# Moving the closing residual update of each token group (gain multiply, add, write to X) from the Vector engine to GpSimd

A Trainium2 kernel in raw Bass, reviewed for correctness before it was run.

## The reference

~~~python
import numpy as np
import jax
import jax.numpy as jnp
def _softmax(x, axis=-1):
    return jax.nn.softmax(x, axis=axis)
def _gelu(x):
    return jax.nn.gelu(x, approximate=True)
def _silu(x):
    return jax.nn.silu(x)
def _sigmoid(x):
    return jax.nn.sigmoid(x)
def _layernorm(x, axis=-1, eps=1e-05):
    m = jnp.mean(x, axis=axis, keepdims=True)
    v = jnp.var(x, axis=axis, keepdims=True)
    return (x - m) / jnp.sqrt(v + eps)
def _scatter_add(tgt, idx, src, axis=0):
    return tgt.at[idx].add(src)
def _segment_sum(src, seg, n):
    return jax.ops.segment_sum(src, seg, n)
kernel_name = 'mk_flamingo_gated_d2_seqx_r8_bc422d'
def setup_inputs(seed: int=0):
    np.random.seed(seed)
    _w = jnp.asarray
    def _rec_inputs():
        import jax
        import jax.numpy as jnp
        _rk = jax.random.key(seed)
        x = 7.22e-05 + 1 * jax.random.normal(jax.random.fold_in(_rk, 1), (16, 56, 128), jnp.float32)
        _lenS = 56 - jax.random.randint(jax.random.fold_in(_rk, 7), (16,), 0, max(1, 56 // 4) + 1, jnp.int32)
        _lenS2 = 1500 - jax.random.randint(jax.random.fold_in(_rk, 8), (16,), 0, max(1, 1500 // 4) + 1, jnp.int32)
        _ctx_1024P = jax.random.normal(jax.random.fold_in(_rk, 11), (16, 16, 128), jnp.float32)
        _ctx_1024c = jax.random.dirichlet(jax.random.fold_in(_rk, 511), 0.3 * jnp.ones((16,), jnp.float32), (16, 1500))
        _ctx_1024t = jnp.einsum('bsk,bkd->bsd', _ctx_1024c, _ctx_1024P)
        _ctx_1024t = _ctx_1024t * jax.lax.rsqrt(jnp.mean(jnp.square(_ctx_1024t)) + 1e-12) * 0.953939
        ctx_1024 = 4.13588e-05 + 0.999923 * (_ctx_1024t + 0.3 * jax.random.normal(jax.random.fold_in(_rk, 611), (16, 1500, 128), jnp.float32))
        _validS = jnp.arange(56)[None, :] < _lenS[:, None]
        _validS2 = jnp.arange(1500)[None, :] < _lenS2[:, None]
        _causal = jnp.tril(jnp.ones((56, 56), dtype=bool))
        mask_BxSxS2_ik1 = jnp.where(jnp.broadcast_to(_validS2[:, None, :], (16, 56, 1500)), 1, 0).astype(jnp.int32)
        _g = jax.random.normal(jax.random.fold_in(_rk, 9001), (2, 2), jnp.float32)
        _g = jnp.sign(_g) * jnp.maximum(jnp.abs(_g), 1.0) + (_g == 0) * 1.0
        g_xattn = _g[0]
        g_ffn = _g[1]
        return (x, ctx_1024, mask_BxSxS2_ik1, g_xattn, g_ffn)
    x, ctx_1024, mask_BxSxS2_ik1, g_xattn, g_ffn = _rec_inputs()
    def _L0_xattn_setup():
        import jax, jax.numpy as jnp
        import numpy as np
        D_MODEL = 128
        NUM_HEADS = 16
        HEAD_DIM = D_MODEL // NUM_HEADS
        B, S = (4, 256)
        key = jax.random.key(seed)
        ks = jax.random.split(key, 11)
        scale = 1.0 / np.sqrt(D_MODEL)
        return {'query': jax.random.normal(ks[0], (B, S, D_MODEL), jnp.float32), 'key': jax.random.normal(ks[1], (B, S, D_MODEL), jnp.float32), 'value': jax.random.normal(ks[2], (B, S, D_MODEL), jnp.float32), 'Wq': jax.random.normal(ks[3], (D_MODEL, D_MODEL), jnp.float32) * scale, 'bq': jnp.zeros((D_MODEL,), jnp.float32), 'Wk': jax.random.normal(ks[4], (D_MODEL, D_MODEL), jnp.float32) * scale, 'bk': jnp.zeros((D_MODEL,), jnp.float32), 'Wv': jax.random.normal(ks[5], (D_MODEL, D_MODEL), jnp.float32) * scale, 'bv': jnp.zeros((D_MODEL,), jnp.float32), 'Wo': jax.random.normal(ks[6], (D_MODEL, D_MODEL), jnp.float32) * scale, 'bo': jnp.zeros((D_MODEL,), jnp.float32)}
    _L0_xattn_all = _L0_xattn_setup()
    _L0_xattn_in = {k: v for k, v in _L0_xattn_all.items() if k in ('Wq', 'bq', 'Wk', 'bk', 'Wv', 'bv', 'Wo', 'bo')}
    del _L0_xattn_all
    def _L0_ffn_setup():
        import jax, jax.numpy as jnp
        import numpy as np
        TOP_K = 2
        key = jax.random.key(seed)
        ks = jax.random.split(key, 6)
        B, S, D, F, E = (2, 256, 128, 512, 8)
        sd = 1.0 / np.sqrt(D)
        sf = 1.0 / np.sqrt(F)
        return {'x': jax.random.normal(ks[0], (B, S, D), jnp.float32), 'gate_w': jax.random.normal(ks[1], (D, E), jnp.float32) * sd, 'w1': jax.random.normal(ks[2], (E, D, F), jnp.float32) * sd, 'b1': jax.random.normal(ks[3], (E, F), jnp.float32) * 0.01, 'w2': jax.random.normal(ks[4], (E, F, D), jnp.float32) * sf, 'b2': jax.random.normal(ks[5], (E, D), jnp.float32) * 0.01}
    _L0_ffn_all = _L0_ffn_setup()
    _L0_ffn_in = {k: v for k, v in _L0_ffn_all.items() if k in ('gate_w', 'w1', 'b1', 'w2', 'b2')}
    del _L0_ffn_all
    def _L1_xattn_setup():
        import jax, jax.numpy as jnp
        import numpy as np
        B, S, D, H = (2, 256, 128, 16)
        HD = D // H
        key = jax.random.key(seed)
        ks = jax.random.split(key, 12)
        s = 1.0 / np.sqrt(D)
        return {'query': jax.random.normal(ks[0], (B, S, D), jnp.float32), 'key': jax.random.normal(ks[1], (B, S, D), jnp.float32), 'value': jax.random.normal(ks[2], (B, S, D), jnp.float32), 'mask': jax.random.randint(ks[3], (B, S, S), 0, 2, jnp.int32), 'wq_kernel': jax.random.normal(ks[4], (D, D), jnp.float32) * s, 'wq_bias': jnp.zeros((D,), jnp.float32), 'wk_kernel': jax.random.normal(ks[5], (D, D), jnp.float32) * s, 'wk_bias': jnp.zeros((D,), jnp.float32), 'wv_kernel': jax.random.normal(ks[6], (D, D), jnp.float32) * s, 'wv_bias': jnp.zeros((D,), jnp.float32), 'wo_kernel': jax.random.normal(ks[7], (D, D), jnp.float32) * s, 'wo_bias': jnp.zeros((D,), jnp.float32)}
    _L1_xattn_all = _L1_xattn_setup()
    _L1_xattn_in = {k: v for k, v in _L1_xattn_all.items() if k in ('wq_kernel', 'wq_bias', 'wk_kernel', 'wk_bias', 'wv_kernel', 'wv_bias', 'wo_kernel', 'wo_bias')}
    del _L1_xattn_all
    def _L1_ffn_setup():
        import jax, jax.numpy as jnp
        import numpy as np
        B, S, D, E, H, K = (4, 256, 128, 8, 64, 2)
        key = jax.random.key(seed)
        ks = jax.random.split(key, 11)
        sc = 0.02
        return {'x': jax.random.normal(ks[0], (B, S, D), dtype=jnp.float32), 'gate_W': jax.random.normal(ks[1], (D, E), dtype=jnp.float32) * sc, 'W1': jax.random.normal(ks[2], (E, D, H), dtype=jnp.float32) * sc, 'b1': jnp.zeros((E, H), dtype=jnp.float32), 'W2': jax.random.normal(ks[3], (E, H, D), dtype=jnp.float32) * sc, 'b2': jnp.zeros((E, D), dtype=jnp.float32), 'Ws1': jax.random.normal(ks[4], (D, H), dtype=jnp.float32) * sc, 'bs1': jnp.zeros((H,), dtype=jnp.float32), 'Ws2': jax.random.normal(ks[5], (H, D), dtype=jnp.float32) * sc, 'bs2': jnp.zeros((D,), dtype=jnp.float32), 'route_scale': jnp.ones((), dtype=jnp.float32)}
    _L1_ffn_all = _L1_ffn_setup()
    _L1_ffn_in = {k: v for k, v in _L1_ffn_all.items() if k in ('gate_W', 'W1', 'b1', 'W2', 'b2', 'Ws1', 'bs1', 'Ws2', 'bs2', 'route_scale')}
    del _L1_ffn_all
    return {'x': x, 'ctx_1024': ctx_1024, 'mask_BxSxS2_ik1': mask_BxSxS2_ik1, 'g_xattn': g_xattn, 'g_ffn': g_ffn, 'L0_xattn_Wq': _L0_xattn_in['Wq'], 'L0_xattn_bq': _L0_xattn_in['bq'], 'L0_xattn_Wk': _L0_xattn_in['Wk'], 'L0_xattn_bk': _L0_xattn_in['bk'], 'L0_xattn_Wv': _L0_xattn_in['Wv'], 'L0_xattn_bv': _L0_xattn_in['bv'], 'L0_xattn_Wo': _L0_xattn_in['Wo'], 'L0_xattn_bo': _L0_xattn_in['bo'], 'L0_ffn_gate_w': _L0_ffn_in['gate_w'], 'L0_ffn_w1': _L0_ffn_in['w1'], 'L0_ffn_b1': _L0_ffn_in['b1'], 'L0_ffn_w2': _L0_ffn_in['w2'], 'L0_ffn_b2': _L0_ffn_in['b2'], 'L1_xattn_wq_kernel': _L1_xattn_in['wq_kernel'], 'L1_xattn_wq_bias': _L1_xattn_in['wq_bias'], 'L1_xattn_wk_kernel': _L1_xattn_in['wk_kernel'], 'L1_xattn_wk_bias': _L1_xattn_in['wk_bias'], 'L1_xattn_wv_kernel': _L1_xattn_in['wv_kernel'], 'L1_xattn_wv_bias': _L1_xattn_in['wv_bias'], 'L1_xattn_wo_kernel': _L1_xattn_in['wo_kernel'], 'L1_xattn_wo_bias': _L1_xattn_in['wo_bias'], 'L1_ffn_gate_W': _L1_ffn_in['gate_W'], 'L1_ffn_W1': _L1_ffn_in['W1'], 'L1_ffn_b1': _L1_ffn_in['b1'], 'L1_ffn_W2': _L1_ffn_in['W2'], 'L1_ffn_b2': _L1_ffn_in['b2'], 'L1_ffn_Ws1': _L1_ffn_in['Ws1'], 'L1_ffn_bs1': _L1_ffn_in['bs1'], 'L1_ffn_Ws2': _L1_ffn_in['Ws2'], 'L1_ffn_bs2': _L1_ffn_in['bs2'], 'L1_ffn_route_scale': _L1_ffn_in['route_scale']}
def reference(x, ctx_1024, mask_BxSxS2_ik1, g_xattn, g_ffn, L0_xattn_Wq, L0_xattn_bq, L0_xattn_Wk, L0_xattn_bk, L0_xattn_Wv, L0_xattn_bv, L0_xattn_Wo, L0_xattn_bo, L0_ffn_gate_w, L0_ffn_w1, L0_ffn_b1, L0_ffn_w2, L0_ffn_b2, L1_xattn_wq_kernel, L1_xattn_wq_bias, L1_xattn_wk_kernel, L1_xattn_wk_bias, L1_xattn_wv_kernel, L1_xattn_wv_bias, L1_xattn_wo_kernel, L1_xattn_wo_bias, L1_ffn_gate_W, L1_ffn_W1, L1_ffn_b1, L1_ffn_W2, L1_ffn_b2, L1_ffn_Ws1, L1_ffn_bs1, L1_ffn_Ws2, L1_ffn_bs2, L1_ffn_route_scale):
    import jax
    import jax.numpy as jnp
    def _L0_xattn_ref(query, key, value, Wq, bq, Wk, bk, Wv, bv, Wo, bo):
        import jax, jax.numpy as jnp
        import numpy as np
        D_MODEL = 128
        NUM_HEADS = 16
        HEAD_DIM = D_MODEL // NUM_HEADS
        B, S = (4, 256)
        b = query.shape[0]
        def split_heads(x):
            return x.reshape(b, -1, NUM_HEADS, HEAD_DIM).transpose(0, 2, 1, 3)
        q = split_heads(query @ Wq.T + bq)
        k = split_heads(key @ Wk.T + bk)
        v = split_heads(value @ Wv.T + bv)
        scores = jnp.einsum('bhqd,bhkd->bhqk', q, k) / np.sqrt(HEAD_DIM)
        weights = jax.nn.softmax(scores, axis=-1)
        out = jnp.einsum('bhqk,bhkd->bhqd', weights, v)
        out = out.transpose(0, 2, 1, 3).reshape(b, -1, D_MODEL)
        return out @ Wo.T + bo
    def _L0_ffn_ref(x, gate_w, w1, b1, w2, b2):
        import jax, jax.numpy as jnp
        import numpy as np
        TOP_K = 2
        B, S, D = x.shape
        T = B * S
        xf = x.reshape(T, D)
        gate_scores = jax.nn.softmax(xf @ gate_w, axis=-1)
        topk_scores, topk_idx = jax.lax.top_k(gate_scores, TOP_K)
        topk_scores = topk_scores / jnp.sum(topk_scores, axis=-1, keepdims=True)
        h = jax.nn.gelu(jnp.einsum('td,edf->etf', xf, w1) + b1[:, None, :], approximate=False)
        y = jnp.einsum('etf,efd->etd', h, w2) + b2[:, None, :]
        tok = jnp.arange(T)
        y_sel = y[topk_idx.T, tok[None, :]]
        out = jnp.einsum('kt,ktd->td', topk_scores.T, y_sel)
        return out.reshape(B, S, D)
    def _L1_xattn_ref(query, key, value, mask, wq_kernel, wq_bias, wk_kernel, wk_bias, wv_kernel, wv_bias, wo_kernel, wo_bias):
        import jax, jax.numpy as jnp
        import numpy as np
        B, S, D, H = (2, 256, 128, 16)
        HD = D // H
        b = query.shape[0]
        def split_heads(x):
            return x.reshape(b, -1, H, HD).transpose(0, 2, 1, 3)
        q = split_heads(query @ wq_kernel + wq_bias)
        k = split_heads(key @ wk_kernel + wk_bias)
        v = split_heads(value @ wv_kernel + wv_bias)
        scores = jnp.einsum('bhqd,bhkd->bhqk', q, k) / jnp.sqrt(jnp.float32(HD))
        m = mask[:, None, :, :]
        scores = jnp.where(m == 0, jnp.float32(-1000000000.0), scores)
        attn = jax.nn.softmax(scores, axis=-1)
        out = jnp.einsum('bhqk,bhkd->bhqd', attn, v)
        out = out.transpose(0, 2, 1, 3).reshape(b, -1, D)
        return out @ wo_kernel + wo_bias
    def _L1_ffn_ref(x, gate_W, W1, b1, W2, b2, Ws1, bs1, Ws2, bs2, route_scale):
        import jax, jax.numpy as jnp
        import numpy as np
        B, S, D, E, H, K = (4, 256, 128, 8, 64, 2)
        scores = jax.nn.sigmoid(x @ gate_W) * route_scale
        topk_scores, topk_idx = jax.lax.top_k(scores, K)
        topk_w = topk_scores / topk_scores.sum(-1, keepdims=True)
        onehot = jax.nn.one_hot(topk_idx, E, dtype=x.dtype)
        gate_full = jnp.einsum('bsk,bske->bse', topk_w, onehot)
        h = jax.nn.gelu(jnp.einsum('bsd,edh->bseh', x, W1) + b1, approximate=False)
        y = jnp.einsum('bseh,ehd->bsed', h, W2) + b2
        expert_out = jnp.einsum('bse,bsed->bsd', gate_full, y)
        shared = jax.nn.gelu(x @ Ws1 + bs1, approximate=False) @ Ws2 + bs2
        return expert_out + shared
    x = x + jnp.tanh(g_xattn[0]) * _L0_xattn_ref(_layernorm(x, axis=-1), ctx_1024, ctx_1024, L0_xattn_Wq, L0_xattn_bq, L0_xattn_Wk, L0_xattn_bk, L0_xattn_Wv, L0_xattn_bv, L0_xattn_Wo, L0_xattn_bo)
    x = x + jnp.tanh(g_ffn[0]) * _L0_ffn_ref(_layernorm(x, axis=-1), L0_ffn_gate_w, L0_ffn_w1, L0_ffn_b1, L0_ffn_w2, L0_ffn_b2)
    x = x + jnp.tanh(g_xattn[1]) * _L1_xattn_ref(_layernorm(x, axis=-1), ctx_1024, ctx_1024, mask_BxSxS2_ik1, L1_xattn_wq_kernel, L1_xattn_wq_bias, L1_xattn_wk_kernel, L1_xattn_wk_bias, L1_xattn_wv_kernel, L1_xattn_wv_bias, L1_xattn_wo_kernel, L1_xattn_wo_bias)
    x = x + jnp.tanh(g_ffn[1]) * _L1_ffn_ref(_layernorm(x, axis=-1), L1_ffn_gate_W, L1_ffn_W1, L1_ffn_b1, L1_ffn_W2, L1_ffn_b2, L1_ffn_Ws1, L1_ffn_bs1, L1_ffn_Ws2, L1_ffn_bs2, L1_ffn_route_scale)
    return x
_drawn_inputs = setup_inputs
def setup_inputs(seed=0):
    import zlib
    import numpy as np
    out = dict(_drawn_inputs(seed))
    spreads = {'g_ffn': (-1.0, 0.6),
     'L0_xattn_bq': (0.0, 0.1),
     'L0_xattn_bk': (0.0, 0.8),
     'L0_xattn_bv': (0.0, 0.1),
     'L0_xattn_bo': (0.0, 0.1),
     'L1_xattn_wq_bias': (0.0, 0.462),
     'L1_xattn_wk_bias': (0.0, 0.8),
     'L1_xattn_wv_bias': (0.0, 0.1),
     'L1_xattn_wo_bias': (0.0, 0.1),
     'L1_ffn_b1': (0.0, 0.8),
     'L1_ffn_b2': (0.0, 0.1),
     'L1_ffn_bs1': (0.0, 0.8),
     'L1_ffn_bs2': (0.0, 0.1)}
    factors = {'L0_ffn_b1': 8.0,
     'L0_ffn_b2': 8.0,
     'L1_ffn_W1': 6.591,
     'L1_ffn_W2': 6.009,
     'L1_ffn_Ws1': 4.639,
     'L1_ffn_Ws2': 4.33}
    for name, (base, spread) in spreads.items():
        noise = np.random.default_rng([zlib.crc32(name.encode()), seed]).standard_normal(out[name].shape)
        drawn = base * np.exp(spread * noise) if base else spread * noise
        out[name] = jnp.asarray(drawn.astype(out[name].dtype))
    for name, factor in factors.items():
        out[name] = (out[name] * factor).astype(out[name].dtype)
    return out
~~~

## The kernel before

This version passed the check below.

Parts that the change does not touch are left out, as marked.

~~~python
from contextlib import ExitStack
import concourse.bass as bass
from concourse import mybir
ALU = mybir.AluOpType
ACT = mybir.ActivationFunctionType
AX = mybir.AxisListType
F32 = mybir.dt.float32
F16 = mybir.dt.float16
I32 = mybir.dt.int32
LAYERS = 2
B, S, D, S2 = 16, 56, 128, 1500
H = 16
HD = D // H
PAIRS = H // 2
PR = 2 * HD
G = B // 2
T = 2 * S
NB = LAYERS * B
KT, KP = 12, 125
CH, CW = 3, 500
KPC = CW // KP
KW = 128
VW = PR + 2
MASK0 = 3 * PR
SHIFT0 = MASK0 + S
ROWS = SHIFT0 + 2
SHIFT0_L0 = 3 * PR
ROWS_L0 = SHIFT0_L0 + 2
HALF = 64
HP = PAIRS // 2
SHW = CW // 2
RING = 4
NMAX = CH * PAIRS
MAXES_PER_KT = NMAX // KT
E_LAG = 3
AV_LAG = E_LAG + 2
QK_SCALE = 4.0
EXP_SCALE = 1.0 / (QK_SCALE * QK_SCALE * float(HD) ** 0.5)
BIG = 32768.0
EPS = 1e-5
E0, F0C = 8, 4
E1, F1 = 8, 64
NE = 8
COLS = {}
# ... lines 45 to 50 left out
NCOLS = _at
BO, GX, GF, RS, NBC = 0, 2 * D, 2 * D + 2, 2 * D + 4, 2 * D + 5
# ... lines 53 to 62 left out
def has_f(s):
    return s % 2 == 0 and 4 <= s <= NB + 2
def has_end(s):
    return s % 2 == 1 and 5 <= s <= NB + 3
def has_mask(s):
    return s == 4 or s % 2 == 0 and B <= s <= NB - 4
def sums_last(s):
    return s == NB + 1
def plain(s):
    return s < NB
def ends(s):
    return s == NB + 3
def is_batch(n):
# ... lines 76 to 88 left out
def fh_uses(s):
# ... lines 90 to 96 left out
    return uses
def fy_uses(s):
    uses = []
    if has_m(s - 1):
        uses.append((1, "ct", 1))
    if has_end(s) and not sums_last(s):
        uses += [(1, "y2", 0), (2, "y3", 1), (4, "yb", 1)]
    if is_batch(s - 2):
        uses.append((5, "sum", 1))
    if sums_last(s):
        uses += [(5, "y0", 0), (5, "y1", 1), (6, "yb", 1)]
    if has_a(s):
        uses += [(7, "y", 1)] + [(7, "y2", 0), (7, "y3", 1)] * sums_last(s) + [(9, "xT", 1), (10, "lg", 1)]
    if has_f(s):
        uses.append((7, "gT", 1))
    if has_f(s) and not sums_last(s + 1):
        uses += [(10, "y0", 0), (10, "y1", 1)]
    return sorted(uses, key=lambda u: u[0])
# ... lines 115 to 125 left out
def gelu_parts(s):
    return 0 if not has_f(s) else 4 if layer_of(s - 3) == 0 else 2
def columns_of(e):
    return slice(D * (e % 4), D * (e % 4 + 1))
def before(uses, s, freed=False):
    return sum(u[2] if freed else 1 for t in range(-1, s) for u in uses(t))
def upto(uses, s, name, freed=False):
    n = before(uses, s, freed)
    for u in uses(s):
        n += u[2] if freed else 1
        if u[1] == name:
            return n
    raise KeyError((s, name))
def links(s):
    n = 0
    if has_m(s - 1):
        n += 2
    if is_batch(s - 2):
        n += 1
    if has_q(s):
        n += 3
    if has_a(s):
        n += 2 + 3 * (layer_of(s - 2) == 0)
    if has_f(s):
        n += 6 + 3 * (layer_of(s - 3) == 1)
    if ends(s):
        n += 4
    return n
def pool_links(s):
    n = 0
    if has_q(s):
        n += 3
    if is_batch(s - 2):
        n += 1
    if has_a(s):
        n += 2
    if has_end(s) and not ends(s):
        n += 3 + plain(s) + plain(s - 1)
    return n
def opens_layer(n):
    return n in (B, B + 1)
def b_total(n, c):
    return sum(96 if layer_of(t) == 0 else 80 if opens_layer(t) and c == CH - 1 else 64 for t in range(n + 1))
def q_total(n):
    return sum(96 if layer_of(t) == 0 else 64 if opens_layer(t) else 48 for t in range(n + 1))
def qexp_total(n):
    return sum(32 if layer_of(t) == 0 else 16 for t in range(n % 2, n + 1, 2))
class Step:
    def __init__(self, s):
        self.s = s
    def at(self, f):
        return f(self.s)
STEPS = range(-1, NB + 4)
def run_steps(step):
    for s in STEPS:
        step(Step(s))
def build(nc, x, ctxT, mask, wpack, bqrow, bcast, wo, bvc, w1_0, w2_0, b2_0, w1_1, w2_1, b2_1, ws2, bs1, out):
    with ExitStack() as ctx:
        def sb(name, shape, dt=F32):
            return ctx.enter_context(nc.sbuf_tensor(name, shape, dt))
        def ps(name, shape):
            return ctx.enter_context(nc.psum_tensor(name, shape, F32))
        def sem(name):
            return ctx.enter_context(nc.semaphore(name))
        W = sb("W", [128, NCOLS])
        def w(name):
            a, b = COLS[name]
            return W[:, a:b]
        bq_row = sb("bq_row", [1, LAYERS * D])
        bc = sb("bc", [128, NBC])
        gains = sb("gains", [128, 4])
        tbo = sb("tbo", [T, LAYERS, D])
        woE = sb("woE", [128, LAYERS, 2, D])
# ... lines 199 to 213 left out
        X = sb("X", [T, G * D])
        C = sb("C", [128, S2])
# ... lines 216 to 225 left out
        V = sb("V", [128, 2, KT, PAIRS, VW])
        P = sb("P", [128, RING, PAIRS * T])
# ... lines 228 to 250 left out
        OM = sb("OM", [128, 2, T])
        rden = sb("rden", [128, T])
        ON = sb("ON", [128, 2, 2, S])
        XF = sb("XF", [T, D])
# ... lines 255 to 267 left out
        HR = sb("HR", [128, E0 * F0C, T])
# ... lines 269 to 320 left out
        block = ctx.enter_context(nc.Block())
        def apart(eng):
            eng.sem_inc(passed, 1)
        def groups(f):
# ... lines 325 to 327 left out
        mask_count = groups(lambda t: has_q(t) and t + 1 >= B)
        def xg(g):
            return X[:, D * (g % G):D * (g % G + 1)]
        maskraw_count = groups(has_mask)
# ... lines 332 to 344 left out
        def _(sp):
            sp.dma_start(W[:, 0:2 * D], wpack[:, 0:2 * D]).then_inc(wk_in, 16)
            sp.dma_start(xg(0), x[0:T, :]).then_inc(x0_in, 16)
            for c in range(CH):
                sp.dma_start(C[:, c * CW:(c + 1) * CW], ctxT[0, :, c * CW:(c + 1) * CW]).then_inc(c0_in[c], 16)
# ... lines 350 to 403 left out
            def step(st):
                s = st.s
                if has_m(s - 1):
                    sp.wait_ge(fy_free, st.at(lambda s: upto(fy_uses, s, "ct", True)))
                    apart(sp)
                    for h in range(2):
# ... lines 410 to 442 left out
                if has_k(s):
                    if s >= 0:
                        key_chunk(st, 1, 0)
                    if has_q(s) and s >= 0:
                        sp.wait_ge(fh_free, st.at(lambda s: upto(fh_uses, s, "q", True)))
                        apart(sp)
                    if s >= 1:
# ... lines 450 to 462 left out
            run_steps(step)
            sp.wait_ge(x_done, 2 * G - 1)
            sp.dma_start(out[0:(G - 1) * T, :].rearrange("(g t) d -> t g d", g=G - 1),
                         X[:, 0:(G - 1) * D].rearrange("t (g d) -> t g d", g=G - 1)).then_inc(stored, 16)
            sp.wait_ge(x_done, 2 * G)
            sp.dma_start(out[(G - 1) * T:, :], X[:, (G - 1) * D:]).then_inc(stored, 16)
            sp.wait_ge(stored, 32)
        @block.gpsimd
        def _(pool):
# ... lines 472 to 493 left out
            def low_part(st, c):
                if not has_k(st.s):
                    return
                cols = slice(c * CW, (c + 1) * CW)
                pool.wait_ge(kv_free, st.at(lambda s: upto(kv_uses, s, f"k{c}", True)))
                apart(pool)
                if st.s >= 0:
# ... lines 501 to 505 left out
            def expert_low(st, i):
                if st.s in (2, 3):
                    e = 4 * (st.s - 2) + i
                    pool.wait_ge(w1_hi, e + 1)
                    apart(pool)
                    nc.gpsimd.tensor_tensor(w1lo[:, e, :], w1raw[:, raw_columns(e)], w1hi[:, e, :], ALU.subtract
                                            ).then_inc(w1_split, 1)
            def mask_part(st, c):
                if has_q(st.s) and st.s + 1 >= B:
                    cols = slice(c * CW, (c + 1) * CW)
                    pool.wait_ge(kop_in[c], b_total(st.s, c))
                    apart(pool)
                    nc.gpsimd.tensor_copy(maskop[:, cols], maskraw[:, cols]).then_inc(maskop_done, 1)
            def step(st):
# ... lines 520 to 525 left out
                def weight_products(k):
                    if has_end(s) and not ends(s) and plain(s if k else s - 1):
                        pool.wait_ge(fy_free, upto(fy_uses, s if k else s - 1, f"y{2 * k + 1}", True))
                        apart(pool)
                        part = ysc[:, k, :, :]
                        link(nc.gpsimd.tensor_tensor(part, part, gate[:, 4 * k:4 * k + 4].unsqueeze(2).broadcast_to([T, 4, D]),
                                                     ALU.mult))
                if has_q(s):
                    pool.wait_ge(statq_done, q_count(s) + 1)
                    apart(pool)
                    link(nc.gpsimd.tensor_scalar(veq[:, :], mvq[:, 1:2], EPS, None, ALU.add))
                    link(nc.gpsimd.tensor_tensor(rsq[:, :], veq[:, :], mhalf[:, :], ALU.pow))
                    if s + 1 >= B:
                        pool.wait_ge(keep_done, mask_count(s) + 1)
                        apart(pool)
                    link(nc.gpsimd.tensor_tensor(rkq[:, :], rsq[:, :], keep[:, :], ALU.mult))
                    if s >= 1:
                        pool.wait_ge(fh_ready, upto(fh_uses, s - 2, "qT"))
                        apart(pool)
                    nc.gpsimd.tensor_scalar(xnq[:, :], xg((s + 1) // 2), mvq[:, 0:1], rkq[:, :],
                                            ALU.subtract, ALU.mult).then_inc(xnq_done, 1)
                low_part(st, 0)
                expert_low(st, 0)
# ... lines 549 to 554 left out
                if is_batch(s - 2):
                    l = layer_of(s - 2)
                    pool.wait_ge(fy_free, upto(fy_uses, s, "sum", True))
                    apart(pool)
                    if s >= 4:
                        pool.wait_ge(fy_ready, upto(fy_uses, s - 2 + (s + 1) % 2, "y"))
                        apart(pool)
                    link(nc.gpsimd.tensor_tensor(OM[:, s % 2, :], OM[:, s % 2, :], rden[:, :], ALU.mult))
                    nc.gpsimd.tensor_tensor(ON[:, :, s % 2, :], OM[:, s % 2, :].rearrange("p (r q) -> p r q", r=2),
                                            bvE[:, l, :].unsqueeze(2).broadcast_to([128, 2, S]),
                                            ALU.add).then_inc(on_done, 1)
                mask_part(st, 2)
                low_part(st, 2)
                expert_low(st, 2)
                expert_low(st, 3)
                if has_a(s):
                    pool.wait_ge(statf_done, a_count(s) + 1)
                    apart(pool)
                    link(nc.gpsimd.tensor_scalar(vef[:, :], mvf[:, 1:2], EPS, None, ALU.add))
                    link(nc.gpsimd.tensor_tensor(rsf[:, :], vef[:, :], mhalf[:, :], ALU.pow))
                    if s >= 5:
                        pool.wait_ge(fy_ready, upto(fy_uses, s - 2, "xT"))
                        apart(pool)
                    nc.gpsimd.tensor_scalar(xnf[:, :], XF[:, :], mvf[:, 0:1], rsf[:, :],
                                            ALU.subtract, ALU.mult).then_inc(xnf_done, 1)
                if has_end(s) and not ends(s):
                    pool.wait_ge(fy_free, upto(fy_uses, s if sums_last(s) else s - 1, "y1", True))
                    apart(pool)
                    y0, y1 = ysc[:, 0, 0:2, :], ysc[:, 1, 0:2, :]
                    link(nc.gpsimd.tensor_tensor(y0, y0, ysc[:, 0, 2:4, :], ALU.add))
                    pool.wait_ge(fy_free, upto(fy_uses, s, "y3", True))
                    apart(pool)
                    link(nc.gpsimd.tensor_tensor(y1, y1, ysc[:, 1, 2:4, :], ALU.add))
                    link(nc.gpsimd.tensor_tensor(y0, y0, y1, ALU.add))
                    nc.gpsimd.tensor_tensor(acc[:, 1, :], ysc[:, 0, 0, :], ysc[:, 0, 1, :], ALU.add).then_inc(ysum_done, 1)
                if has_mask(s):
                    pool.wait_ge(mask_in, 16 * (maskraw_count(s) + 1))
                    apart(pool)
                    nc.gpsimd.tensor_scalar(maskraw[:, :], maskin[:, :], 0, -BIG, ALU.is_equal, ALU.mult
                                            ).then_inc(mask_done, 1)
                assert linked[0] == pool_links(s), (s, linked[0], pool_links(s))
                if s <= NB - 3:
                    for c in range(CH):
                        cols = slice(c * CW, (c + 1) * CW)
                        if c == 0:
                            pool.wait_ge(c_in, st.at(lambda s: 16 * (s + 2)))
                            apart(pool)
                        if s >= 0:
                            pool.wait_ge(kv_ready, st.at(lambda s: upto(kv_uses, s, f"v{c}")))
                            apart(pool)
                        nc.gpsimd.tensor_copy(Chi[:, s % 2, cols], C[:, cols]).then_inc(chi_done, 1)
                        pool.wait_ge(chi_done, st.at(lambda s: CH * (s + 1) + c + 1))
                        nc.gpsimd.tensor_tensor(Clo[:, s % 2, cols], C[:, cols], Chi[:, s % 2, cols], ALU.subtract
                                                ).then_inc(ctx_split, 1)
            run_steps(step)
        @block.scalar
        def _(act):
            at = COLS["bk0"][0]
            for h in range(2):
                act.dma_start(bkp[HALF * h:HALF * (h + 1), :],
                              wpack[:, at:at + 2].rearrange("(r h p) c -> h r p c", r=PR, h=2)[h]).then_inc(bias_in, 16)
            for h in range(2):
                act.dma_start(bq_row[:, HALF * h:HALF * (h + 1)].rearrange("o (r p) -> o r p", r=PR),
                              bqrow[:, 0:D].rearrange("o (r h p) -> h o r p", r=PR, h=2)[h]).then_inc(bias_in, 16)
            act.dma_start(bq_row[:, D:], bqrow[:, D:]).then_inc(bias_in, 16)
            for c in range(CH):
                cols = slice(c * CW, (c + 1) * CW)
                act.wait_ge(c0_in[c], 16)
                nc.scalar.activation(Chi[:, 0, cols], C[:, cols], ACT.Copy).then_inc(init_chi, 1)
# ... lines 624 to 627 left out
            def early_loads(s, kt):
                if s == -1 and kt == 5:
                    act.wait_ge(fh_free, upto(fh_uses, s, "q", True))
                    queries(act, 0)
                if s == 0 and kt == 0:
# ... lines 633 to 646 left out
                if s == 0 and kt == 11:
                    act.wait_ge(bc_in, 16)
                    nc.scalar.activation(gains[:, :], bc[:, GX:GX + 4], ACT.Tanh).then_inc(init_a, 1)
            def exps(st, kt, h):
                back, tile = tile_at(kt, E_LAG)
                if not is_batch(st.s - back):
                    return
                slot = tile % RING
# ... lines 655 to 659 left out
            def products_out(s, use):
                k = int(use[1]) // 2
                act.wait_ge(fy_ready, upto(fy_uses, s, use))
                if use == "y1" and s >= 6:
                    act.wait_ge(ysum_done, end_count(s))
                nc.scalar.activation(ysc[:, k, :, :], pFY[0:T, 0:4 * D].rearrange("t (e d) -> t e d", e=4), ACT.Copy
                                     ).then_inc(fy_free, 1)
            def gelus(s):
                act.wait_ge(fh_free, before(fh_uses, s + 1, True))
                if layer_of(s - 3) == 0:
                    for part in range(4):
# ... lines 671 to 675 left out
            def step(st):
                s = st.s
                def evacuate(kt):
                    for use in [u[1] for u in kv_uses(s) if u[0] == kt]:
                        c = int(use[1])
                        act.wait_ge(kv_ready, st.at(lambda s: upto(kv_uses, s, use)))
                        if use[0] == "k":
                            if s >= 0:
# ... lines 684 to 730 left out
        def _(dve):
# ... lines 732 to 764 left out
            def key_bias():
                dve.wait_ge(bias_in, 16 * 5)
                nc.vector.tensor_scalar(bkp[:, :], bkp[:, :], QK_SCALE, None, ALU.mult).then_inc(init_b, 1)
            def other_weights():
                dve.wait_ge(w_in, 16)
# ... lines 770 to 775 left out
            def masks():
# ... lines 777 to 779 left out
                for k, (a, b) in enumerate(((0, HD), (HD, PR), (PR, PR + 1), (PR + 1, VW))):
                    nc.vector.tensor_reduce(rowmask[:, k:k + 1], ig[:, :, a:b], AX.XY, ALU.add).then_inc(init_l, 1)
                dve.wait_ge(init_l, 5)
                nc.vector.tensor_tensor(headmask[:, :], rowmask[:, 0:2], rowmask[:, 2:4], ALU.add).then_inc(init_l, 1)
            def output_biases():
                dve.wait_ge(wo_in, 16 * 8)
                dve.wait_ge(init_a, 1)
                dve.wait_ge(init_l, 6)
                for l in range(LAYERS):
                    nc.vector.tensor_scalar(tbo[:, l, :], bc[0:T, BO + l * D:BO + (l + 1) * D], gains[0:T, l:l + 1], None,
                                            ALU.mult).then_inc(init_l, 1)
                dve.wait_ge(init_l, 8)
            def links_before(s):
                return sum(links(t) for t in range(-1, s))
            def step(st):
# ... lines 795 to 803 left out
                def ready(sem_, uses, back, name):
                    dve.wait_ge(sem_, st.at(lambda s: upto(uses, s - back, name)))
                def freed(sem_, uses, back, name):
                    dve.wait_ge(sem_, st.at(lambda s: upto(uses, s - back, name, True)))
                def hidden(back, use):
                    e, t = int(use[1]), s - back
                    ready(fh_ready, fh_uses, back, use)
                    if layer_of(t - 2 if has_a(t) else t - 3) == 0:
                        nc.vector.tensor_tensor(
                            HR[:, F0C * e:F0C * (e + 1), :], pFH[:, 0:F0C * T].rearrange("p (c t) -> p c t", c=F0C),
                            w("b1_0")[:, F0C * e:F0C * (e + 1)].unsqueeze(2).broadcast_to([128, F0C, T]),
                            ALU.add).then_inc(fh_free, 1)
                    elif e == 0:
                        nc.vector.tensor_tensor(
                            HR[:, 0:4, :], pFH[:, 0:4 * T].rearrange("p (c t) -> p c t", c=4),
                            w("b1_1").unsqueeze(2).broadcast_to([128, 4, T]), ALU.add).then_inc(fh_free, 1)
                    else:
                        nc.vector.tensor_scalar(HR[0:F1, 4, :], pFH[0:F1, 0:T], bs1b[:, 0:1], None, ALU.add
                                                ).then_inc(fh_free, 1)
                def from_fh(back, use):
# ... lines 824 to 827 left out
                    elif use == "q":
# ... lines 829 to 835 left out
                        for j in range(2):
                            link(nc.vector.tensor_scalar(qhi[:, :, j, :], q, own[:, j:j + 1], None, ALU.mult))
                        for j in range(2):
                            nc.vector.scalar_tensor_tensor(out=qlo[:, :, j, :], in0=q, scalar=own[:, j:j + 1],
                                                           in1=qhi[:, :, j, :], op0=ALU.mult, op1=ALU.subtract
                                                           ).then_inc(fh_free, 1)
                    else:
                        hidden(back, use)
                def from_fy(back, use):
                    ready(fy_ready, fy_uses, back, use)
                    l = layer_of(s - back - 2)
                    if use == "ct":
                        if s > 1:
                            dve.wait_ge(shift_in, 32 * (s - 1))
                        nc.vector.tensor_copy(ct[:, :], pFY[0:2 * PAIRS, 0:T // 2].bitcast(F16)).then_inc(fy_free, 1)
                    elif use == "sum":
                        if s > 2:
                            dve.wait_ge(on_done, st.at(lambda s: s - 2))
                        nc.vector.reciprocal(rden[:, :], pFY[:, 0:T]).then_inc(fy_free, 1)
                    elif use == "y":
                        if s >= 5:
                            dve.wait_ge(xnf_done, a_count(s))
                            dve.wait_ge(fy_ready, upto(fy_uses, s - 2, "xT"))
                        nc.vector.scalar_tensor_tensor(out=xnf[:, :], in0=pFY[0:T, 0:D], scalar=gains[0:T, l:l + 1],
                                                       in1=xg((s - back - 3) // 2), op0=ALU.mult, op1=ALU.add
                                                       ).then_inc(fy_free, 1)
                        freed(fy_free, fy_uses, back, use)
                        link(nc.vector.tensor_tensor(XF[:, :], xnf[:, :], tbo[:, l, :], ALU.add))
                        link(nc.vector.bn_stats(stf[:, :], XF[:, :]), alone=True)
                        nc.vector.bn_aggr(mvf[:, :], stf[:, :]).then_inc(statf_done, 1)
                    elif use == "xT":
                        if l == 0:
                            link(nc.vector.tensor_copy(xnfT[:, :], pFY[:, 0:T]))
                            link(nc.vector.tensor_copy(xfhi[:, :], pFY[:, 0:T]))
                            nc.vector.tensor_tensor(xflo[:, :], pFY[:, 0:T], xfhi[:, :], ALU.subtract).then_inc(fy_free, 1)
                        else:
                            nc.vector.tensor_copy(xnfT[:, :], pFY[:, 0:T]).then_inc(fy_free, 1)
                    elif use == "lg":
                        nc.vector.tensor_copy(lg[:, :], pFY[0:T, 0:NE]).then_inc(fy_free, 1)
                        freed(fy_free, fy_uses, back, use)
                        if l == 0:
                            link(nc.vector.tensor_reduce(lmax[:, :], lg[:, :], AX.X, ALU.max))
                        nc.vector.tensor_scalar(lneg[:, :], lmax[:, :] if l == 0 else lg[:, 0:1], -1.0, None,
                                                ALU.mult).then_inc(logit_done, 1)
                    elif use == "gT":
                        nc.vector.tensor_copy(gateT[:, :], pFY[0:NE + 1, 0:T]).then_inc(fy_free, 1)
                    elif use == "yb":
                        l = layer_of(s - 4)
                        nc.vector.scalar_tensor_tensor(out=acc[:, 0, :], in0=pFY[0:T, 0:D], scalar=gains[0:T, 2 + l:3 + l],
                                                       in1=XF[:, :], op0=ALU.mult, op1=ALU.add).then_inc(fy_free, 1)
                    elif use in ("y1", "y3") and plain(s - back):
                        pass
                    elif use in ("y1", "y3"):
                        k = int(use[1]) // 2
                        nc.vector.tensor_tensor(ysc[:, k, :, :], pFY[0:T, 0:4 * D].rearrange("t (e d) -> t e d", e=4),
                                                gate[:, 4 * k:4 * k + 4].unsqueeze(2).broadcast_to([T, 4, D]),
                                                ALU.mult).then_inc(fy_free, 1)
                def shares(kt):
                    p = ge if layer_of(s - 3) == 0 else gp
                    if kt == 1:
                        dve.wait_ge(gexp_done, a_count(s))
                        if layer_of(s - 3) == 1:
                            link(nc.vector.tensor_scalar(g1[:, :], ge[:, :], 1.0, None, ALU.add))
                            link(nc.vector.reciprocal(g2[:, :], g1[:, :]))
                            link(nc.vector.tensor_scalar(gp[:, :], g2[:, :], bc[0:T, RS:RS + 1], None, ALU.mult))
                    if kt == 2:
                        link(nc.vector.max(out=top[:, :], in_=p[:, :]))
                    if kt == 3:
                        link(nc.vector.memset(top[:, 2:8], -1.0e30))
                        link(nc.vector.match_replace(out=rest[:, :], in_to_replace=top[:, :], in_values=p[:, :], imm_value=0.0))
                    if kt == 4:
                        link(nc.vector.tensor_tensor(gden[:, :], top[:, 0:1], top[:, 1:2], ALU.add))
                        link(nc.vector.tensor_tensor(gsp[:, :], p[:, :], rest[:, :], ALU.subtract))
                    if kt == 5:
                        link(nc.vector.reciprocal(grd[:, :], gden[:, :]))
                        nc.vector.tensor_scalar(gate[:, 0:NE], gsp[:, :], grd[:, :], None, ALU.mult).then_inc(gate_done, 1)
                def largest(m):
                    c, i = divmod(m, PAIRS)
                    p = HP * (1 - m % 2) + i // 2 if layer_of(s) == 0 else i
                    nc.vector.tensor_reduce(mx[:, s % 2, c, p:p + 1], pMX[0:T, m % 2, 0:CW], AX.X, ALU.max
                                            ).then_inc(max_done, 1)
                if s == 3:
                    dve.wait_ge(f_in, 16 * 4)
                for kt in range(KT):
                    if s == 3 and kt == 11:
                        dve.wait_ge(w1_split, E0)
                    if s == 1 and kt == 8:
                        output_biases()
                    if kt == 0 and has_m(s - 1):
                        dve.wait_ge(max_done, st.at(lambda s: NMAX * s))
                        link(nc.vector.tensor_reduce(m8[:, :], mx[:, (s - 1) % 2, :, :].rearrange("t c p -> t p c"), AX.X, ALU.max))
                        if s > 1:
                            dve.wait_ge(fy_ready, st.at(lambda s: upto(fy_uses, s - 1, "ct")))
                        mh = m8[:, :].rearrange("t (h p) -> t h p", h=2)
                        link(nc.vector.tensor_scalar(cc[:, :, 0, :], mh, 1.0 / BIG, None, ALU.mult))
                        nc.vector.scalar_tensor_tensor(out=cc[:, :, 1, :], in0=cc[:, :, 0, :], scalar=-BIG, in1=mh,
                                                       op0=ALU.mult, op1=ALU.add).then_inc(cc_ready, 1)
                    for back, use in issued_before(fy_uses, s, kt):
                        if use != "ct":
                            from_fy(back, use)
                    for back, use in issued_before(fh_uses, s, kt):
                        from_fh(back, use)
                    if kt == AV_LAG and is_batch(s - 2):
                        dve.wait_ge(av_done, st.at(lambda s: KT * (s - 1)))
                        if s >= 4:
                            dve.wait_ge(on_done, st.at(lambda s: s - 3))
                        of = pO[:, 0:2 * T].rearrange("p (r j q) -> p j r q", r=2, j=2)
                        om = OM[:, s % 2, :].rearrange("p (r q) -> p r q", r=2)
                        link(nc.vector.tensor_scalar(om, of[:, 0], headmask[:, 0:1], None, ALU.mult))
                        nc.vector.scalar_tensor_tensor(out=om, in0=of[:, 1], scalar=headmask[:, 1:2], in1=om,
                                                       op0=ALU.mult, op1=ALU.add).then_inc(o_free, 1)
                    if has_m(s):
                        m = MAXES_PER_KT * kt
                        dve.wait_ge(mx_ready, st.at(lambda s: NMAX * s + m + 1))
                        largest(m)
                    if kt == 1 and has_m(s - 1):
                        from_fy(0, "ct")
                    if has_m(s):
                        m = MAXES_PER_KT * kt + 1
                        dve.wait_ge(mx_ready, st.at(lambda s: NMAX * s + m + 1))
                        largest(m)
                    if has_f(s):
                        shares(kt)
                    if ends(s) and kt == 3:
                        y0, y1 = ysc[:, 0, 0:2, :], ysc[:, 1, 0:2, :]
                        link(nc.vector.tensor_tensor(y0, y0, ysc[:, 0, 2:4, :], ALU.add))
                        link(nc.vector.tensor_tensor(y1, y1, ysc[:, 1, 2:4, :], ALU.add))
                        link(nc.vector.tensor_tensor(y0, y0, y1, ALU.add))
                        link(nc.vector.tensor_tensor(acc[:, 1, :], ysc[:, 0, 0, :], ysc[:, 0, 1, :], ALU.add))
                    if has_end(s) and kt == 11:
                        if not ends(s):
                            dve.wait_ge(ysum_done, end_count(s) + 1)
                        dve.wait_ge(fy_free, upto(fy_uses, s, "yb", True))
                        g = 2 + layer_of(s - 4)
                        nc.vector.scalar_tensor_tensor(out=xg((s - 5) // 2), in0=acc[:, 1, :],
                                                       scalar=gains[0:T, g:g + 1], in1=acc[:, 0, :],
                                                       op0=ALU.mult, op1=ALU.add).then_inc(x_done, 1)
                    if has_q(s) and kt == 1:
                        if s + 1 >= B:
                            dve.wait_ge(x_done, st.at(lambda s: (s + 1 - B) // 2 + 1))
                        if s >= 1:
                            dve.wait_ge(xnq_done, q_count(s))
                        if s == -1:
                            dve.wait_ge(x0_in, 16)
                        if s == 1:
                            dve.wait_ge(x_in, 16)
                        link(nc.vector.bn_stats(stq[:, :], xg((s + 1) // 2)), alone=True)
                        nc.vector.bn_aggr(mvq[:, :], stq[:, :]).then_inc(statq_done, 1)
                    if s == -1 and kt == 1:
                        low_context(0)
                        key_bias()
                        low_context(1)
                    if s == -1 and kt == 2:
                        low_context(2)
                    if s == -1 and kt == 5:
                        other_weights()
                        masks()
                    if has_q(s) and s + 1 >= B and kt == 2:
                        dve.wait_ge(masksum_done, st.at(lambda s: mask_count(s) + 1))
                        nc.vector.tensor_scalar(keep[:, :], masksum[:, :], -BIG * (S2 - 0.5), None, ALU.is_gt
                                                ).then_inc(keep_done, 1)
                assert linked[0] == links(s), (s, linked[0], links(s))
            run_steps(step)
        @block.tensor
        def _(pe):
# ... lines 1001 to 1009 left out
            def score_half(st, kt, h):
                back, tile = tile_at(kt, E_LAG)
                n = st.s - back
                if not is_batch(n):
                    return
                if h == 0:
# ... lines 1016 to 1019 left out
                for i in range(HP):
# ... lines 1021 to 1024 left out
                    mm = nc.tensor.matmul(pST[0:keys.stop - keys.start, h, i * T:(i + 1) * T],
                                          kop[rows, b, slot, keys],
                                          qexp[rows, b, slot, :, :].rearrange("r j q -> r (j q)"),
                                          start=True, stop=True)
                mm.then_inc(st_ready, 1)
            def weigh(st, kt):
                back, last = tile_at(kt, AV_LAG)
                if not is_batch(st.s - back) or last % 2 == 0:
                    return
                b = (st.s - back) % 2
                if last == 1:
                    pe.wait_ge(kv_free, st.at(lambda s: upto(kv_uses, s - back, "v2", True)))
                    if st.s > back:
                        pe.wait_ge(o_free, st.at(lambda s: s - back))
                for tile in (last - 1, last):
                    for r in range(2):
                        pe.wait_ge(exp_done, 2 * (KT * (st.s - back) + tile) + r + 1)
                        for g in range(4):
                            p = 4 * r + g
                            mm = nc.tensor.matmul(pO[32 * g:32 * g + VW, r * T:(r + 1) * T],
                                                  V[0:KP, b, tile, p, :], P[0:KP, tile % RING, p * T:(p + 1) * T],
                                                  start=(tile == 0 and r == 0), stop=(tile == KT - 1),
                                                  skip_group_check=True)
                    mm.then_inc(av_done, 1)
            def max_scores(st, m):
# ... lines 1050 to 1062 left out
                nc.tensor.matmul(pMX[0:T, m % 2, 0:CW], qmax[rows, b, slot, :, :].rearrange("r j q -> r (j q)"),
                                 kop[rows, b, slot, c * CW:(c + 1) * CW], start=True, stop=True).then_inc(mx_ready, 1)
            def step(st):
                s = st.s
# ... lines 1067 to 1107 left out
                def small(use):
# ... lines 1109 to 1136 left out
                    else:
# ... lines 1138 to 1145 left out
                        if l == 1 and i % 2:
                            pe.wait_ge(fy_ready, upto(fy_uses, s, f"y{i - 1}"))
                        for e in experts_of(l, i):
                            o = pFY[0:T, columns_of(e)]
# ... lines 1150 to 1158 left out
                for kt in range(KT):
# ... lines 1160 to 1198 left out
                    for use in [u[1] for u in fh_uses(s) if u[0] == kt]:
# ... lines 1200 to 1204 left out
                        elif use == "q":
# ... lines 1206 to 1213 left out
                            nc.tensor.matmul(pFH[:, 0:T], bq, keepT[:, :],
                                             start=False, stop=True).then_inc(fh_ready, 1)
                        else:
                            e = int(use[1:])
# ... lines 1218 to 1235 left out
def kernel(**inputs):
# ... lines 1237 to 1270 left out
    for name, a in arrays.items():
        a = np.ascontiguousarray(a)
        given[f"in_{name}"] = a
        args.append(nc.dram_tensor(f"in_{name}", a.shape, mybir.dt.from_np(a.dtype), kind="ExternalInput").ap())
    args.append(nc.dram_tensor("out_0", (B * S, D), F32, kind="ExternalOutput").ap())
# ... lines 1276 to 1279 left out
~~~

## The change

The change takes the last FFN operation of a group off the Vector queue. GpSimd already forms the expert sum in `acc[:, 1, :]`. It now also scales that sum by the tanh gain, adds `acc[:, 0, :]`, writes `xg((s - 5) // 2)` and raises `x_done`. The final group, at `ends(s)`, stays on the Vector engine, and new waits on `x_done` and `ysum_done` replace the ordering that the old Vector wait supplied.

~~~diff
--- before.py
+++ after.py
@@ -159,9 +159,9 @@
         n += 1
     if has_a(s):
         n += 2
     if has_end(s) and not ends(s):
-        n += 3 + plain(s) + plain(s - 1)
+        n += 4 + plain(s) + plain(s - 1)
     return n
 def opens_layer(n):
     return n in (B, B + 1)
 def b_total(n, c):
@@ -586,8 +586,15 @@
                     apart(pool)
                     link(nc.gpsimd.tensor_tensor(y1, y1, ysc[:, 1, 2:4, :], ALU.add))
                     link(nc.gpsimd.tensor_tensor(y0, y0, y1, ALU.add))
                     nc.gpsimd.tensor_tensor(acc[:, 1, :], ysc[:, 0, 0, :], ysc[:, 0, 1, :], ALU.add).then_inc(ysum_done, 1)
+                    pool.wait_ge(ysum_done, end_count(s) + 1)
+                    apart(pool)
+                    g = 2 + layer_of(s - 4)
+                    link(nc.gpsimd.tensor_scalar(acc[:, 1, :], acc[:, 1, :], gains[0:T, g:g + 1], None, ALU.mult))
+                    pool.wait_ge(fy_free, upto(fy_uses, s, "yb", True))
+                    apart(pool)
+                    nc.gpsimd.tensor_tensor(xg((s - 5) // 2), acc[:, 1, :], acc[:, 0, :], ALU.add).then_inc(x_done, 1)
                 if has_mask(s):
                     pool.wait_ge(mask_in, 16 * (maskraw_count(s) + 1))
                     apart(pool)
                     nc.gpsimd.tensor_scalar(maskraw[:, :], maskin[:, :], 0, -BIG, ALU.is_equal, ALU.mult
@@ -880,14 +887,18 @@
                     elif use == "gT":
                         nc.vector.tensor_copy(gateT[:, :], pFY[0:NE + 1, 0:T]).then_inc(fy_free, 1)
                     elif use == "yb":
                         l = layer_of(s - 4)
+                        if s >= 7:
+                            dve.wait_ge(x_done, end_count(s))
                         nc.vector.scalar_tensor_tensor(out=acc[:, 0, :], in0=pFY[0:T, 0:D], scalar=gains[0:T, 2 + l:3 + l],
                                                        in1=XF[:, :], op0=ALU.mult, op1=ALU.add).then_inc(fy_free, 1)
                     elif use in ("y1", "y3") and plain(s - back):
                         pass
                     elif use in ("y1", "y3"):
                         k = int(use[1]) // 2
+                        if k == 0 and end_count(s - back):
+                            dve.wait_ge(ysum_done, end_count(s - back))
                         nc.vector.tensor_tensor(ysc[:, k, :, :], pFY[0:T, 0:4 * D].rearrange("t (e d) -> t e d", e=4),
                                                 gate[:, 4 * k:4 * k + 4].unsqueeze(2).broadcast_to([T, 4, D]),
                                                 ALU.mult).then_inc(fy_free, 1)
                 def shares(kt):
@@ -961,11 +972,9 @@
                         link(nc.vector.tensor_tensor(y0, y0, ysc[:, 0, 2:4, :], ALU.add))
                         link(nc.vector.tensor_tensor(y1, y1, ysc[:, 1, 2:4, :], ALU.add))
                         link(nc.vector.tensor_tensor(y0, y0, y1, ALU.add))
                         link(nc.vector.tensor_tensor(acc[:, 1, :], ysc[:, 0, 0, :], ysc[:, 0, 1, :], ALU.add))
-                    if has_end(s) and kt == 11:
-                        if not ends(s):
-                            dve.wait_ge(ysum_done, end_count(s) + 1)
+                    if ends(s) and kt == 11:
                         dve.wait_ge(fy_free, upto(fy_uses, s, "yb", True))
                         g = 2 + layer_of(s - 4)
                         nc.vector.scalar_tensor_tensor(out=xg((s - 5) // 2), in0=acc[:, 1, :],
                                                        scalar=gains[0:T, g:g + 1], in1=acc[:, 0, :],
~~~

## The check

The check is the build for the chip, then a run in the instruction-level simulator with its race detector on. The run must end, and the outputs must be finite and agree with the reference within bounds. The ways it can end:

A. it passes
B. a data race: two accesses to the same memory (SBUF, PSUM or DRAM) that nothing orders, a PSUM bank conflict among them
C. a semaphore race: a wait that different increments can meet, or an increment or clear that is not ordered with a wait and can change what the wait sees
D. deadlock or hang: instructions wait on each other for ever, whether the build finds the cycle, the simulator stops, or the run times out
E. NaN or inf turns up in an output or on the way
F. wrong values: finite, but they differ from the reference by more than the check allows
G. a read of memory that was never written or still holds another tile's data, or an access out of bounds
H. the build refuses the kernel: no space, an operand or instruction that the hardware rules do not allow, or a check of the builder such as low-precision accumulation
I. the chip stops the program with an error

## The review, before the run

Constants: NB = 32. `has_end` holds at s = 5, 7, …, 35, which is 16 steps. `ends` is s = 35 and `sums_last` is s = 33. `end_count` is not shown; its uses fit a count of earlier end steps, so `end_count(33)` = 14 and `end_count(35)` = 15.

**Counts.**
- `x_done` gets 15 increments from Pool (s = 5…33) and one from DVE (s = 35). That matches the SP waits of 15 and 16.
- DVE's increment follows its own `dve.wait_ge(x_done, end_count(s))` with 15 in `yb` at s = 35, so the two incrementing engines are ordered.
- Pool gains one `link` per end step, and `n += 4 + plain(s) + plain(s - 1)` matches it. DVE's link count does not change.

**Deadlock.** Pool's new `fy_free` wait for `yb` is already met by its earlier waits: `sum` in ordinary steps, and `y3` at s = 33. DVE's wait in `yb` needs only Pool's step s-2. No cycle found.

**X.** `bn_stats` waits on `x_done`. The Pool read for `xnq` follows `statq_done`. The residual read in `y` comes later on DVE. The old value's last DVE read is `y` at s-2, before the `fy_free` value that Pool waits for. Safe.

**gains on Pool.** Act writes it at s = 0, DVE waits on `init_a` at s = 1, and later `fy_free` increments carry that order to Pool. Safe.

**acc[:, 0].** DVE writes it in `yb` and Pool waits for that use. The next overwrite waits on `x_done`. Safe.

**ysc.** Act's `y1` keeps its `ysum_done` wait. DVE's `y1` at s = 33 and 34 now waits for 14 and 15, and `y3` follows it on the same engine. Safe.

**gate.** The removed kt 11 wait also protected `gate`, which Pool reads in `weight_products`. PE's `y` matmul consumes `ON`, which Pool writes after those linked products. DVE then waits on `y` before the next `shares`. This appears safe, although the PE lines and the call sites are not shown.

**acc[:, 1], steps 5 to 33.** Only Pool touches it. The Trainium skill's GPSIMD Engine Reference warns that consecutive Pool instructions are no barrier between cores. Here the `ysum_done` wait and the `link` separate the sum, the scaling and the add. Reuse two steps later is ordered through `x_done`, DVE's `yb` and `fy_free`. Safe.

**acc[:, 1], from step 33 to step 35.** This place deserves the least trust. At s = 33 Pool does the following in order:
1. It writes the sum and raises `ysum_done` to 15.
2. It rewrites `acc[:, 1, :]` in place with the gain.
3. It reads `acc[:, 1, :]` for the X add and raises `x_done` to 15.

At s = 35 DVE writes the same bytes under `if ends(s) and kt == 3:` with `link(nc.vector.tensor_tensor(acc[:, 1, :], …))`. Its latest synchronisation with this Pool sequence is `y1` of step 34, `dve.wait_ge(ysum_done, 15)`. That covers item 1 only.

The wait that covers items 2 and 3 is `x_done >= 15`, and it sits in `yb`. That use is issued at kt 4, so DVE reaches the wait after the kt 3 write.

No other path closes the gap. `xnf_done` and `on_done` of step 33 are raised before Pool's end block. Pool raises nothing after the X add except `x_done`, and it has no work at 34 or 35 that DVE could wait on. The old code had no such hole, because Pool's last touch of `acc[:, 1]` was the one that raised `ysum_done`, and DVE itself did the later read.

In time, Pool very likely finishes long before, since DVE still has two gate products and three adds to do. The values would then be right, but the order is luck. A detector that works from semaphore order should report Pool's scaling write or add read against DVE's write.

**Numerics and rules.** The arithmetic is the same in fp32, no PSUM operand is on Pool, and a `[T, 1]` scalar on Pool is already used for `xnq`.

Chances: A 0.17, B 0.73, C 0.03, D 0.02, E 0.01, F 0.02, G 0.01, H 0.01, I 0.00.

Forecast: B

## The result

The version failed with a data race.

~~~text
RaceCondition: Single-core race (core 0)
WRITE(acc) without proper synchronization with prior op READ(acc) which is Pool instruction #730, but this WRITE is only synchronized with Pool instructions through #728.
Prior Instruction I-3964 :  PL TensorTensor out=[dt.float32@X_set+768:[[1024, 112], [1, 128]]] in=[dt.float32@acc_set+128:[[256, 112], [1, 128]], dt.float32@acc_set:[[256, 112], [1, 128]]] op=AluOpType.add  update:S[x_done]++1
Current Instruction I-10034 : DVE TensorTensor wait:S[dve_link]>=323 out=[dt.float32@acc_set+128:[[256, 112], [1, 128]]] in=[dt.float32@ysc_set:[[1024, 112], [1, 128]], dt.float32@ysc_set+128:[[1024, 112], [1, 128]]] op=AluOpType.add  update:S[dve_link]++1
~~~

## The repair

A later version passed the same check. Against the failing version:

~~~diff
--- before.py
+++ after.py
@@ -962,18 +962,19 @@
                     if kt == 1 and has_m(s - 1):
                         from_fy(0, "ct")
                     if has_m(s):
                         m = MAXES_PER_KT * kt + 1
                         dve.wait_ge(mx_ready, st.at(lambda s: NMAX * s + m + 1))
                         largest(m)
                     if has_f(s):
                         shares(kt)
                     if ends(s) and kt == 3:
+                        dve.wait_ge(x_done, end_count(s))
                         y0, y1 = ysc[:, 0, 0:2, :], ysc[:, 1, 0:2, :]
                         link(nc.vector.tensor_tensor(y0, y0, ysc[:, 0, 2:4, :], ALU.add))
                         link(nc.vector.tensor_tensor(y1, y1, ysc[:, 1, 2:4, :], ALU.add))
                         link(nc.vector.tensor_tensor(y0, y0, y1, ALU.add))
                         link(nc.vector.tensor_tensor(acc[:, 1, :], ysc[:, 0, 0, :], ysc[:, 0, 1, :], ALU.add))
                     if ends(s) and kt == 11:
                         dve.wait_ge(fy_free, upto(fy_uses, s, "yb", True))
                         g = 2 + layer_of(s - 4)
                         nc.vector.scalar_tensor_tensor(out=xg((s - 5) // 2), in0=acc[:, 1, :],
~~~

## Why

**The fault.** After the change, Pool's end block touches `acc[:, 1, :]` three times:
1. The sum writes it and raises `ysum_done`.
2. `link(nc.gpsimd.tensor_scalar(acc[:, 1, :], acc[:, 1, :], gains[0:T, g:g + 1], None, ALU.mult))` rewrites it in place.
3. `nc.gpsimd.tensor_tensor(xg((s - 5) // 2), acc[:, 1, :], acc[:, 0, :], ALU.add).then_inc(x_done, 1)` reads it.

Before the change, the sum was Pool's last access to these bytes and DVE did the later read itself. A DVE wait on `ysum_done` was then enough to cover Pool. It is no longer enough, because two accesses now follow that increment. `x_done`, raised by the second of them, covers both.

One DVE line still relied on the old arrangement. Under `if ends(s) and kt == 3:`, at step 35, DVE writes the same bytes with `link(nc.vector.tensor_tensor(acc[:, 1, :], ysc[:, 0, 0, :], ysc[:, 0, 1, :], ALU.add))`.

**How the message comes about.** The prior instruction writes `X_set+768`, which is group slot 768 / 128 = 6 of 8. `(s - 5) // 2` modulo 8 gives 6 at s = 17 and s = 33. The s = 17 add is covered by later `x_done` waits in `yb`, so the reported one is s = 33. Its inputs are `acc_set+128` and `acc_set`, that is `acc[:, 1, :]` and `acc[:, 0, :]`.

The current instruction is a DVE add into `acc_set+128`. The only such write in the printed DVE code is the `ends(s)` one, so it is step 35. Its own wait is only `dve_link`.

The tool says DVE is synchronized through Pool #728 and that the read is #730. This fits #728 being the sum that raised `ysum_done`, #729 the scaling and #730 the add. The numbering of #728 and #729 is inferred from code order.

DVE does hold a wait for `x_done` at 15, in `yb`. At step 35 `yb` is issued at kt 4, so that wait comes after the kt 3 write.

**The repair.** It adds one line, `dve.wait_ge(x_done, end_count(s))`, at the head of the kt 3 block. With 15 end steps before step 35, the value is 15, which only Pool's add of step 33 can complete. The scaling precedes that add through `link`, so both late accesses are covered. This is a real ordering and not merely silence from the checker.

The wait stands ahead of three adds on `ysc` that do not need it; only the fourth add does. The other lines of the hunk are context. The `yb` wait becomes redundant at step 35 but at earlier steps still orders the overwrite of `acc[:, 0, :]` after Pool's read; whether another path already orders it there is not settled by the printed lines.

Since the repaired version differs by this line alone and passes, the rest of the change (the link count, the `ysum_done` wait in `y1`, the move of X to Pool) is sound under this check.

**Not settled.** No run shows the simulated times of the two accesses, or whether the values of the failing version would have been right.

## On a chip

The fault is a real missing order on a chip as well: the Trainium skill's "Trainium Architecture — The Big Picture" says that engines run in parallel and that unsynchronised access to the same memory is a hazard. If Pool lagged far enough, its step 33 add could read the last group's unscaled sum and write a wrong X for the group before it. No run shows whether that happens in practice; from the code, Pool's accesses belong to step 33 and DVE's write to step 35, so it may seldom or never bite.

## The review in hindsight

The review was right, and named the buffer, the two steps and both instructions. The deciding step was to follow `acc[:, 1, :]` beyond the ordinary trips into the special last one. There it asked which increment DVE had last seen: "That covers item 1 only." It then placed the covering wait in code order: "That use is issued at kt 4, so DVE reaches the wait after the kt 3 write." The tool's "#730" against "#728" fits that same gap of two instructions.

It also kept value and order apart, granting that Pool "very likely finishes long before" without letting that count as synchronisation.

The claim that Pool has no work at steps 34 or 35 that DVE could wait on rested on more than the printed code: it depends on `has_k`, `has_q`, `is_batch` and `has_a`, whose definitions are not printed. The result bears it out.

## What to carry to other kernels

When work on a buffer that follows a semaphore increment moves to the engine that raises it, that increment no longer marks the engine's last use of the buffer. List every later writer of the buffer, and every later reader if the moved work writes it, and check that each is ordered after the new last increment.

Include the special first and last trips that take another path. A correct wait placed a few instructions after the write it should guard orders nothing for that write.
